# A change to a kernel

A Trainium2 kernel in raw Bass. Each change is traced through the code before it is run; then its result is given, and at the end why.

## The inputs

From the reference program:

~~~python
kernel_name = 'mk_macaron_d2_jaxref_r8_4f1001'
~~~

The reference program's inputs, by name, type and shape:

~~~text
L0_attn_hidden_states: float32 [4, 1024, 256]
L0_attn_Wq: float32 [2048, 256]
L0_attn_bq: float32 [2048]
L0_attn_Wk: float32 [512, 256]
L0_attn_bk: float32 [512]
L0_attn_Wv: float32 [512, 256]
L0_attn_bv: float32 [512]
L0_attn_Wo: float32 [256, 2048]
L0_ffn_weight: float32 [256, 256]
L0_ffn_bias: float32 [256]
L1_attn_w_qkv: float32 [256, 6144]
L1_attn_w_out: float32 [2048, 256]
L1_ffn_Wr: float32 [256, 1]
L1_ffn_br: float32 [1]
L1_ffn_W1: float32 [256, 1024]
L1_ffn_b1: float32 [1024]
L1_ffn_W2: float32 [1024, 256]
L1_ffn_b2: float32 [256]
~~~

## The kernel

This version passes the check below. Parts that the changes do not touch are left out, as marked.

~~~python
import concourse.bass as bass
from concourse import mybir
from contextlib import ExitStack
F32 = mybir.dt.float32
F32R = mybir.dt.float32r
BF16 = mybir.dt.bfloat16
ALU = mybir.AluOpType
ACT = mybir.ActivationFunctionType
AX = mybir.AxisListType
P = 128
B, S, D = 4, 1024, 256
KT = D // P
TB = S // P
NT = B * TB
H, HD = 16, 128
KVH = 4
GQ = H // KVH
CH = 512
NC = S // CH
TC = CH // P
# ... lines 21 to 28 left out
def split3(nc, out, ah, al, bh, bl, start, stop):
    nc.tensor.matmul(out, al, bh, start=start, stop=False)
    nc.tensor.matmul(out, ah, bh, start=False, stop=False)
    return nc.tensor.matmul(out, ah, bl, start=False, stop=stop)
FIRST, MID, LAST, TAIL, AHEAD = "first", "mid", "last", "tail", "ahead"
class Shared:
    def __init__(self, nc, ctx):
        def sb(name, shape, dt):
            return ctx.enter_context(nc.sbuf_tensor(name, shape, dt))
        self.x = sb("x_resident", [P, NT, D], F32)
        self.ident = sb("ident", [P, P], F32)
# ... lines 40 to 45 left out
        self.stats = sb("ln_stats", [P, LNT, 6], F32)
# ... lines 47 to 49 left out
        self.rstd = sb("ln_rstd", [P, LNT], F32)
        self.nc = nc
        self.sems = []
    def sem(self, name):
        self.sems.append(self.nc.alloc_semaphore(name=name))
        return self.sems[-1]
# ... lines 56 to 61 left out
        def sb(name, shape, dt):
            return ctx.enter_context(nc.sbuf_tensor(name, shape, dt))
# ... lines 64 to 70 left out
        ps_s = ctx.enter_context(nc.psum_tensor("ps_s", [P, D], F32))
        s_x, s_w, s_id, s_v, s_t = (sh.sem(n) for n in ("u_x", "u_w", "u_ident", "u_dve", "u_pe"))
# ... lines 73 to 122 left out
def aggregate(nc, dve, sh, s_mv, g, n=TB):
    mean_e, m2_e, mean_o, m2_o = (sh.stats[:, 0:n, i] for i in (1, 2, 4, 5))
    nc.vector.tensor_tensor(sh.agg[:, 0, 0:n], mean_e, mean_o, ALU.subtract).then_inc(s_mv, 1)
    nc.vector.tensor_tensor(sh.agg[:, 1, 0:n], mean_e, mean_o, ALU.add).then_inc(s_mv, 1)
    nc.vector.tensor_tensor(sh.agg[:, 2, 0:n], m2_e, m2_o, ALU.add)
    dve.wait_ge(s_mv, 5 * g + 2)
    nc.vector.scalar_tensor_tensor(sh.agg[:, 3, 0:n], sh.agg[:, 0, 0:n], 0.25, sh.agg[:, 0, 0:n],
                                   ALU.mult, ALU.mult).then_inc(s_mv, 1)
    nc.vector.tensor_scalar(sh.mean[:, 0:n], sh.agg[:, 1, 0:n], 0.5, None, ALU.mult).then_inc(s_mv, 1)
    dve.wait_ge(s_mv, 5 * g + 3)
    nc.vector.scalar_tensor_tensor(sh.var[:, 0:n], sh.agg[:, 2, 0:n], 1.0 / D, sh.agg[:, 3, 0:n],
                                   ALU.mult, ALU.add).then_inc(s_mv, 1)
def layernorm_tile(nc, sh, out, x_tile, j):
    return nc.vector.tensor_scalar(out, x_tile, sh.mean[:, j:j + 1], sh.rstd[:, j:j + 1], ALU.subtract, ALU.mult)
def x_tile(sh, t):
    return sh.x[:, bass.ds(t, 1), :].rearrange("p a d -> p (a d)")
# ... lines 139 to 141 left out
        def sb(name, shape, dt):
            return ctx.enter_context(nc.sbuf_tensor(f"{tag}_{name}", shape, dt))
        xn = sb("xn", [P, G, D], F32)
        amax = sb("amax", [P, G], F32)
        scale = sb("scale", [P, 2, G], F32)
# ... lines 147 to 151 left out
        ps_t = [ctx.enter_context(nc.psum_tensor(f"{tag}_ps_t{i}", [P, 4, KT, P], BF16)) for i in range(2)]
# ... lines 153 to 276 left out
        self.stats, self.mv, self.eps, self.rstd = (sh.sem(f"{tag}_{n}") for n in ("stats", "mv", "eps", "rstd"))
def ln_statistics(nc, dve, sh, ln, g, tile0, n=TB):
    for j in range(n):
        nc.vector.bn_stats(sh.stats[:, j, :], x_tile(sh, tile0 + j)).then_inc(ln.stats, 1)
    dve.wait_ge(ln.stats, g * n + n)
    aggregate(nc, dve, sh, ln.mv, g, n)
def ln_rstd(nc, pool, sh, ln, g, n=TB):
    pool.wait_ge(ln.mv, 5 * g + 5)
    nc.gpsimd.tensor_tensor(sh.rstd[:, 0:n], sh.var[:, 0:n], sh.eps[:, 0:n], ALU.add).then_inc(ln.eps, 1)
    pool.wait_ge(ln.eps, g + 1)
    nc.gpsimd.tensor_tensor(sh.rstd[:, 0:n], sh.rstd[:, 0:n], sh.mhalf[:, 0:n], ALU.pow).then_inc(ln.rstd, 1)
def linear_attention_phase(nc, sh, kv_w, kv_b, q_w, out_w):
# ... lines 289 to 294 left out
    with ExitStack() as ctx:
        def sb(name, shape, dt):
            return ctx.enter_context(nc.sbuf_tensor(f"li_{name}", shape, dt))
        def pair(name, shape):
            return sb(f"{name}_hi", shape, F32R), sb(f"{name}_lo", shape, F32R)
        def sem(name):
            return sh.sem(f"li_{name}")
        xn = sb("xn", [P, TB, D], F32)
        xh, xl = pair("xnT", [P, KT, S])
        wh, wl = pair("wkv", [P, KT, 2 * KV])
# ... lines 305 to 315 left out
        bias = sb("bias", [P, 2, 2], F32)
        norm = sb("norm", [P, TC], F32)
        rnorm = sb("rnorm", [P, TC], F32)
        zero = sb("zero", [P, KT * HD], F32)
        ps_a = [ctx.enter_context(nc.psum_tensor(f"li_ps_a{i}", [P, 2 * CH], F32)) for i in range(2)]
        ps_y = ctx.enter_context(nc.psum_tensor("li_ps_y", [P, 4, CH], F32))
        ln = Ln(sh, "li")
        s_w, s_wh, s_wl, s_ones, s_xn, s_xT, s_xh, s_xl = (sem(n) for n in (
            "w", "wh", "wl", "ones", "xn", "xT", "xh", "xl"))
        s_kv, s_z, s_u, s_e, s_phik = (sem(n) for n in ("kv", "z", "u", "e", "phik"))
        s_kh, s_kl, s_vh, s_vl = (sem(n) for n in ("kh", "kl", "vh", "vl"))
# ... lines 327 to 331 left out
        s_q, s_uq, s_eq, s_f, s_ph, s_pl, s_y, s_norm, s_rn, s_x = (sem(n) for n in (
            "q", "uq", "eq", "f", "ph", "pl", "y", "norm", "rn", "x"))
# ... lines 334 to 338 left out
        def values(kv, t):
            return kv[:, t, KV:].rearrange("p (a b) -> p a b", a=2)[:, :, 0:2 * HD]
        def steps(eng, b, step, after=None):
# ... lines 342 to 509 left out
            def normalise(b, c):
                dve.wait_ge(ln.rstd, b + 1)
                for j in range(c * TC, (c + 1) * TC):
                    last = layernorm_tile(nc, sh, xn[:, j, :], x_tile(sh, b * TB + j), j)
                last.then_inc(s_xn, 1)
# ... lines 515 to 668 left out
def routed_ffn_phase(nc, sh, tag, a):
    JUNK = 4
    with ExitStack() as ctx:
        def sb(name, shape, dt):
            return ctx.enter_context(nc.sbuf_tensor(f"{tag}_{name}", shape, dt))
        def pair(name, shape):
            return sb(f"{name}_hi", shape, F32R), sb(f"{name}_lo", shape, F32R)
        def sem(name):
            return sh.sem(f"{tag}_{name}")
        xn = sb("xn", [P, NT, D], F32)
        w_raw = sb("w_raw", [P, KT * DFF], F32)
        w1h, w1l = pair("w1", [P, KT, DFF])
        w2h, w2l = pair("w2", [P, FT, D])
        zero = sb("zero", [P, KT * DFF // 4], F32)
# ... lines 683 to 688 left out
        before = sb("before", [P, P], F32)
# ... lines 690 to 694 left out
        nmax = sb("nmax", [P, B], F32)
# ... lines 696 to 703 left out
        half = sb("half", [P, NC, TC, D], F32)
# ... lines 705 to 711 left out
        ps_r = [ctx.enter_context(nc.psum_tensor(f"{tag}_ps_r{i}", [P, S], F32)) for i in range(2)]
        ps_t = [ctx.enter_context(nc.psum_tensor(f"{tag}_ps_t{i}", [P, 4, P], F32)) for i in range(2)]
        ps_f = ctx.enter_context(nc.psum_tensor(f"{tag}_ps_f", [P, KT, TOPK], F32))
        ps_z = ctx.enter_context(nc.psum_tensor(f"{tag}_ps_z", [P, 2, TB], F32))
        ln = Ln(sh, tag)
        s_w1, s_w2, s_small, s_const, s_io, s_wsplit = (sem(n) for n in ("w1", "w2", "small", "const", "io", "wsplit"))
        s_xn, s_dot, s_l, s_r, s_nm, s_cnt, s_cmp, s_rank, s_sel, s_hot = (sem(n) for n in (
            "xn", "dot", "l", "r", "nm", "cnt", "cmp", "rank", "sel", "hot"))
        s_half = sem("half")
        s_part, s_col = sem("part"), sem("col")
        s_e, s_es, s_z, s_zs, s_zi, s_wt = (sem(n) for n in ("e", "es", "z", "zs", "zi", "wt"))
        s_f, s_fh, s_fl, s_t, s_hotT = (sem(n) for n in ("f", "fh", "fl", "t", "hotT"))
        s_h, s_g, s_gh, s_gl, s_o, s_ob, s_oh, s_ol, s_y, s_x = (sem(n) for n in (
# ... lines 725 to 729 left out
        def _(sp):
# ... lines 731 to 738 left out
        def _(pool):
# ... lines 740 to 751 left out
            def add_half(b):
                for c in range(NC):
                    pool.wait_ge(s_half, NC * b + c + 1)
                    at = slice(b * TB + TC * c, b * TB + TC * c + TC)
                    last = nc.gpsimd.tensor_tensor(sh.x[:, at, :], half[:, c], sh.x[:, at, :], ALU.add)
                last.then_inc(s_x, 1)
            def split(raw, high, low, count):
                n = zero.shape[1]
                for i in range(4):
                    nc.gpsimd.tensor_tensor(high[:, i * n:(i + 1) * n], raw[:, i * n:(i + 1) * n], zero[:],
                                            ALU.add).then_inc(s_wsplit, 1)
                pool.wait_ge(s_wsplit, count + 4)
                nc.gpsimd.tensor_tensor(low, raw[:], high.bitcast(F32), ALU.subtract).then_inc(s_wsplit, 1)
# ... lines 765 to 777 left out
        def _(dve):
# ... lines 779 to 798 left out
            def compare(b):
# ... lines 800 to 805 left out
                for j in range(TB):
                    t = b * TB + j
                    own = logit[:, t:t + 1]
# ... lines 809 to 833 left out
            def gathered(b):
                bt = slice(b * TB, (b + 1) * TB)
                at = (slice(None), slice(None), slice(b * TOPK, (b + 1) * TOPK))
# ... lines 837 to 864 left out
            for k in range(FT):
                dve.wait_ge(s_gh, k + 1)
                nc.vector.tensor_tensor(gl[:, k, :], g[:, k % 2, :], gh[:, k, :].bitcast(F32), ALU.subtract).then_inc(s_gl, 1)
            dve.wait_ge(s_wt, B)
            def output(b):
                dve.wait_ge(s_o, b + 1)
                if b >= 2:
                    dve.wait_ge(s_ol, b - 1)
                nc.vector.tensor_tensor(o[:, b % 2, :], ps_t[b % 2][:].rearrange("p a b -> p (a b)")[:, 0:D], b2[:],
                                        ALU.add).then_inc(s_ob, 1)
                dve.wait_ge(s_oh, b + 1)
                nc.vector.tensor_tensor(ol[:, b % 2, :], o[:, b % 2, :], oh[:, b % 2, :].bitcast(F32),
                                        ALU.subtract).then_inc(s_ol, 1)
            def scatter(b):
                for j in range(TB):
# ... lines 880 to 882 left out
                    src = ps_r[j // 4][:, (j % 4) * D:(j % 4 + 1) * D]
                    last = nc.vector.scalar_tensor_tensor(sh.x[:, t, :], src, weight[:, t:t + 1], sh.x[:, t, :],
# ... lines 885 to 894 left out
        def _(act):
            def rows(b):
                bt = slice(b * TB, (b + 1) * TB)
                act.wait_ge(s_nm, b + 1)
                nc.scalar.activation(ex[:, bt], logit[:, bt], ACT.Exp, bias=nmax[:, b:b + 1]).then_inc(s_e, 1)
                act.wait_ge(s_f, b + 1)
                nc.scalar.activation(fh[:, :, b * TOPK:(b + 1) * TOPK], ps_f[:], ACT.Copy).then_inc(s_fh, 1)
                for c in range(2):
                    act.wait_ge(s_t, 2 * b + c + 1)
                    nc.scalar.activation(hotT[:, b * TB + 4 * c:b * TB + 4 * c + 4, :], ps_t[c][:], ACT.Copy).then_inc(s_hotT, 1)
            def halve(b):
                for c in range(NC):
                    act.wait_ge(s_xn, TB * b + TC * c + TC)
                    if b:
                        act.wait_ge(s_x, b)
                    at = slice(b * TB + TC * c, b * TB + TC * c + TC)
                    nc.scalar.activation(half[:, c], xn[:, at, :], ACT.Copy, scale=0.5).then_inc(s_half, 1)
# ... lines 912 to 916 left out
            for k in range(FT):
# ... lines 918 to 920 left out
                nc.scalar.activation(g[:, k % 2, :], ps_r[(k % 4) // 2][:, (k % 2) * CH:(k % 2 + 1) * CH], ACT.Gelu,
                                     bias=b1[:, k:k + 1]).then_inc(s_g, 1)
                act.wait_ge(s_g, k + 1)
                nc.scalar.activation(gh[:, k, :], g[:, k % 2, :], ACT.Copy).then_inc(s_gh, 1)
            for b in range(B):
# ... lines 926 to 928 left out
                nc.scalar.activation(oh[:, b % 2, :], o[:, b % 2, :], ACT.Copy).then_inc(s_oh, 1)
        @block.tensor
        def _(pe):
            pe.wait_ge(s_const, 5 + TB)
            def rows(b):
# ... lines 934 to 976 left out
            for k in range(FT):
                if k >= 4:
                    pe.wait_ge(s_g, k - 3)
                out = ps_r[(k % 4) // 2][:, (k % 2) * CH:(k % 2 + 1) * CH]
                for i in range(KT):
                    last = split3(nc, out, w1h[:, i, k * P:(k + 1) * P], w1l[:, i, k * P:(k + 1) * P], fh[:, i, :], fl[:, i, :],
# ... lines 983 to 986 left out
            def output(b):
                if b >= 2:
                    pe.wait_ge(s_ob, b - 1)
                out = ps_t[b % 2][:].rearrange("p a b -> p (a b)")[:, 0:D]
                rs = slice(b * TOPK, (b + 1) * TOPK)
                for k in range(FT):
                    if b == 0:
                        pe.wait_ge(s_gl, k + 1)
                    last = split3(nc, out, gh[:, k, rs], gl[:, k, rs], w2h[:, k, :], w2l[:, k, :],
                                  start=(k == 0), stop=(k == FT - 1))
                last.then_inc(s_o, 1)
            def scatter(b):
                pe.wait_ge(s_ol, b + 1)
# ... lines 1000 to 1004 left out
                    nc.tensor.matmul(out, hotT[:, t, :], ol[:, b % 2, :], start=True, stop=False)
                    last = nc.tensor.matmul(out, hotT[:, t, :], oh[:, b % 2, :], start=False, stop=True)
                    if j % 2:
                        last.then_inc(s_y, 1)
            output(0)
            for b in range(B):
# ... lines 1011 to 1038 stand in the diff
        def pair(name, shape):
# ... lines 1040 to 1054 stand in the diff
        rsum = sb("row_sum", [P, 2, TB], F32)
        rinv = sb("row_inv", [P, 2, TB], F32)
        ps_s = [ctx.enter_context(nc.psum_tensor(f"at_ps_s{i}", [P, S], F32)) for i in range(2)]
        ps_t = ctx.enter_context(nc.psum_tensor("at_ps_t", [P, 4, P], F32))
        ps_o = ctx.enter_context(nc.psum_tensor("at_ps_o", [P, CH], F32))
# ... lines 1060 to 1229 stand in the diff
                                                negate=True).then_inc(s_max, 1)
# ... lines 1231 to 1372 stand in the diff
        setup_phase(nc, sh, a["x"], a["ffn_w"], a["ffn_b"])
        quant_ffn_phase(nc, sh, "qa")
        linear_attention_phase(nc, sh, a["lin_kv_w"], a["lin_kv_b"], a["lin_q_w"], a["lin_out_w"])
        sh.recycle()
        quant_ffn_phase(nc, sh, "qb")
        routed_ffn_phase(nc, sh, "fa", a)
# ... lines 1379 to 1381 left out
def kernel(**inputs):
    import numpy as np
    import concourse.bacc as bacc
    from concourse.bass_utils import run_bass_kernel_spmd as run
# ... lines 1386 to 1388 left out
    arrays = {
        "x": tr("L0_attn_hidden_states").reshape(B * S, D),
        "ffn_w": tr("L0_ffn_weight"),
        "ffn_b": tr("L0_ffn_bias"),
        "lin_kv_w": kv_w.reshape(2 * KVH * HD, KT, P).transpose(2, 1, 0).reshape(P, KT * 2 * KVH * HD),
        "lin_kv_b": np.concatenate([tr("L0_attn_bk"), tr("L0_attn_bv")]),
        "lin_q_w": np.concatenate([
            tr("L0_attn_Wq").reshape(H, HD, KT, P).transpose(0, 3, 2, 1).reshape(H, P, KT * HD),
            tr("L0_attn_bq").reshape(H, HD, 1)], axis=2),
        "lin_out_w": tr("L0_attn_Wo").reshape(D, KVH, GQ, HD).transpose(1, 3, 2, 0).reshape(KVH, HD, GQ * D),
# ... lines 1399 to 1417 left out
~~~

## The check

Each version is built for the chip and then run in the instruction-level simulator with its race detector on. The run must end, and the outputs must be finite and agree with the reference within bounds. A version can fail by a data race, a semaphore race, a deadlock, NaN or inf, wrong values, a read of memory that it has not written, or a refusal by the build. The simulator fills memory that was never written with NaN and refuses most reads of bytes that still belong to an earlier tile.

## Change 1, to the kernel above

~~~diff
--- before.py
+++ after.py
@@ -1011,28 +1011,45 @@
                 if b < B - 1:
                     output(b + 1)
                 scatter(b)
-JOBS = [(0, "K", 0), (0, "VT", 0), (1, "K", 1), (2, "Y", 0), (3, "Y", 1), (4, "VT", 1),
-        (4, "V", 0), (5, "Q", 0), (5, "V", 1), (6, "Y", 2), (7, "Y", 3), (7, "Q", 1)]
-LATE = {("V", 1)}
-def taken_in(mode, slot, late):
-    return [(bank, kind, part) for bank, at, kind, part in jobs_of(mode)
-            if slot is None or ((kind, part) in LATE) == late and slot == at + late]
-def jobs_of(mode):
-    has_last, has_next = mode in (MID, LAST, TAIL), mode in (FIRST, MID, AHEAD)
-    return [(k % 2, slot, kind, part) for k, (slot, kind, part) in enumerate(JOBS)
-            if (has_last if kind == "Y" else has_next)]
-def bank_before(mode, bank, kind, part):
-    before = {AHEAD: None, FIRST: AHEAD, MID: MID, LAST: MID, TAIL: LAST}[mode]
-    seen = [(b, k, p, 0) for b, _, k, p in jobs_of(mode)]
-    at = seen.index((bank, kind, part, 0))
-    seen = ([(b, k, p, 1) for b, _, k, p in jobs_of(before)] if before else []) + seen[:at]
-    seen = [(k, p, back) for b, k, p, back in seen if b == bank]
-    return seen[-1] if seen else None
-GB = 2
-UNITS = GB * H
+UNITS = B * H
 SC = float(HD) ** -0.5
+RING = 4
+NORM_UNIT, TURN_UNIT = 7, 9
+def attention_jobs():
+    order, place, highs = {}, {}, {}
+    for u in range(-1, UNITS + 1):
+        own, nxt, last = 0 <= u < UNITS, u + 1 < UNITS, u >= 1
+        h = u % H
+        rows = []
+        if nxt:
+            rows += [(0, "K", u + 1, 0, False), (1, "K", u + 1, 1, False)]
+        if last:
+            rows += [(2, "Y", u - 1, 0, False), (3, "Y", u - 1, 1, False)]
+        if own and u // H < B - 1 and TURN_UNIT <= h < TURN_UNIT + 4:
+            rows += [(3, "X", u // H + 1, h - TURN_UNIT, True)]
+        if u % 2 and nxt:
+            rows += [(4, "V", (u + 1) // 2, 0, False)]
+        if u % 2 == 0 and own:
+            rows += [(4, "V", u // 2, 2, False)]
+        if nxt:
+            rows += [(5, "Q", u + 1, 0, False)]
+        if u % 2 and nxt:
+            rows += [(5, "V", (u + 1) // 2, 1, True)]
+        if u % 2 == 0 and own:
+            rows += [(5, "V", u // 2, 3, True)]
+        if last:
+            rows += [(6, "Y", u - 1, 2, False), (7, "Y", u - 1, 3, False)]
+        if nxt:
+            rows += [(7, "Q", u + 1, 1, False)]
+        order[u] = rows
+        for _, kind, v, part, _ in rows:
+            place[kind, v, part] = len(place)
+            if kind != "Y":
+                highs[kind, v, part] = len(highs)
+    return order, place, highs
 def attention_phase(nc, sh, w_in):
     WK, WQ, WV, WO = 0, 1, 2, 3
+    order, place, highs = attention_jobs()
     with ExitStack() as ctx:
         def sb(name, shape, dt):
             return ctx.enter_context(nc.sbuf_tensor(f"at_{name}", shape, dt))
@@ -1040,15 +1057,16 @@
             return sb(f"{name}_hi", shape, F32R), sb(f"{name}_lo", shape, F32R)
         def sem(name):
             return sh.sem(f"at_{name}")
-        xh, xl = pair("xnT", [P, GB, KT, S])
-        wst = sb("w_raw", [P, 4, KT * HD], F32)
-        wh, wl = pair("w", [P, 4, KT * HD])
+        xh, xl = pair("xnT", [P, 2, KT, S])
+        xs = sb("xn", [P, 2, 2 * D], F32)
+        raw = sb("w_raw", [P, RING, KT * HD], F32)
+        wh, wl = pair("w", [P, 3, KT * HD])
+        wvh, wvl = pair("wv", [P, KT, 2 * HD])
         qh, ql = pair("q", [P, S])
         kh, kl = pair("k", [P, 2, S])
-        vT = sb("vT", [P, S], F32)
         zero = sb("zero", [P, D], F32)
-        vh, vl = pair("v", [P, 2, TB, HD])
-        prob = sb("prob", [P, 4, S], F32)
+        vh, vl = pair("v", [P, 2, TB, 2 * HD])
+        prob = sb("prob", [P, 2, S], F32)
         ph, pl = pair("probT", [P, 2, TB, CH])
         oh, ol = pair("oT", [P, CH])
         nmax = sb("neg_max", [P, TB], F32)
@@ -1060,170 +1078,180 @@
         ps_job = [ctx.enter_context(nc.psum_tensor(f"at_ps_job{i}", [P, CH], F32)) for i in range(2)]
         ln = Ln(sh, "at")
         s_zero = sem("zero")
-        s_xn, s_xT, s_xh, s_xl = (sem(n) for n in ("xn", "xT", "xh", "xl"))
-        s_wdma = [sem(f"wdma{i}") for i in range(4)]
-        s_wh, s_wl = ([sem(f"w{n}{i}") for i in range(4)] for n in "hl")
+        s_xn, s_xT, s_xh, s_xl, s_xs = (sem(n) for n in ("xn", "xT", "xh", "xl", "xs"))
+        s_raw = [sem(f"raw{i}") for i in range(RING)]
+        s_wh, s_split = sem("wh"), sem("split")
+        s_w = [sem(f"w{i}") for i in range(4)]
         s_score, s_max, s_exp, s_rinv = (sem(n) for n in ("score", "max", "exp", "rinv"))
         s_pT, s_ph, s_pl = (sem(n) for n in ("pT", "ph", "pl"))
         s_o, s_oh, s_ol = (sem(n) for n in ("o", "oh", "ol"))
-        s_made = {k: sem(f"made_{k}") for k in ("K", "Q", "V", "VT", "Y")}
-        s_high = {k: sem(f"high_{k}") for k in ("K", "Q", "V")}
-        s_taken = {k: sem(f"taken_{k}") for k in ("K", "Q", "V", "VT", "Y")}
-        parts = {"K": 2, "Q": 2, "V": 2, "VT": 2, "Y": 4}
+        s_made, s_high, s_taken = sem("made"), sem("high"), sem("taken")
         block = ctx.enter_context(nc.Block())
-        def unit_of(kind, u):
-            return u - 1 if kind == "Y" else u + 1
-        def sweep(eng, gi, unit):
-            u0 = gi * UNITS
-            unit(FIRST, u0, 0, gi)
-            unit(MID, u0 + 1, 1, gi)
-            for h in range(1, H - 1):
-                for b in range(GB):
-                    unit(MID, u0 + h * GB + b, b, gi)
-            unit(MID, u0 + UNITS - 2, 0, gi)
-            unit(LAST, u0 + UNITS - 1, 1, gi)
-            unit(TAIL, u0 + UNITS, 0, gi)
+        def bank(kind, v, part):
+            return ps_job[place[kind, v, part] % 2]
+        def weight_pieces():
+            yield from ((WK, 0), (WV, 0), (WV, 1), (WQ, 0), (WK, 1), (WQ, 1))
+            for u in range(UNITS):
+                if u + 2 < UNITS:
+                    yield WK, u + 2
+                    if u % 2 == 0:
+                        yield WV, u + 2
+                        yield WV, u + 3
+                yield WO, u
+                if u + 2 < UNITS:
+                    yield WQ, u + 2
         @block.sync
         def _(sp):
-            def load(h, part, n):
-                if n is not None:
-                    sp.wait_ge(s_wl[part], n)
-                sp.dma_start(wst[:, part, :], w_in[bass.ds(h, 1), :, part * D:(part + 1) * D]
-                             .rearrange("a p d -> p (a d)")).then_inc(s_wdma[part], 16)
-            for part in (WK, WV, WQ, WO):
-                load(0, part, None)
-            for h in range(1, H):
-                for part in (WK, WV, WQ, WO):
-                    load(h, part, h)
-            for h in range(0, H):
-                for part in (WK, WV, WQ, WO):
-                    load(h, part, h + H)
+            for n, (part, v) in enumerate(weight_pieces()):
+                if n >= RING:
+                    sp.wait_ge(s_split, n - RING + 1)
+                sp.dma_start(raw[:, n % RING, :], w_in[v % H, :, part * D:(part + 1) * D]).then_inc(s_raw[n % RING], 16)
         @block.gpsimd
         def _(pool):
-            def split(part, n, used, count):
-                pool.wait_ge(s_wdma[part], 16 * n + 16)
-                if count is not None:
-                    pool.wait_ge(used, count)
-                nc.gpsimd.tensor_tensor(wh[:, part, :], wst[:, part, :], zero[:], ALU.add).then_inc(s_wh[part], 1)
-                pool.wait_ge(s_wh[part], n + 1)
-                nc.gpsimd.tensor_tensor(wl[:, part, :], wst[:, part, :], wh[:, part, :].bitcast(F32),
-                                        ALU.subtract).then_inc(s_wl[part], 1)
             nc.gpsimd.memset(zero[:], 0.0).then_inc(s_zero, 1)
             pool.wait_ge(s_zero, 1)
-            for gi in range(0, 2):
-                ln_rstd(nc, pool, sh, ln, gi, GB * TB)
-                n = gi * H
-                split(WK, n, None, None)
-                split(WV, n, None, None)
-                split(WQ, n, None, None)
-                split(WO, n, None, None)
-                for h in range(1, H):
-                    m = gi * H + h
-                    done = GB * m
-                    split(WK, m, s_made["K"], parts["K"] * done)
-                    split(WV, m, s_made["VT"], parts["VT"] * done)
-                    split(WQ, m, s_made["Q"], parts["Q"] * done)
-                    split(WO, m, s_made["Y"], parts["Y"] * done)
+            ln_rstd(nc, pool, sh, ln, 0)
+            zero3 = zero[:].rearrange("p (k d) -> p k d", k=KT)
+            for n, (part, v) in enumerate(weight_pieces()):
+                pool.wait_ge(s_raw[n % RING], 16 * (n // RING) + 16)
+                if part == WV:
+                    hi, lo = (w[:, :, (v % 2) * HD:(v % 2 + 1) * HD] for w in (wvh, wvl))
+                    src, nil = raw[:, n % RING, :].rearrange("p (k d) -> p k d", k=KT), zero3
+                    if v >= 2:
+                        pool.wait_ge(s_made, place["V", v // 2 - 1, 3] + 1)
+                else:
+                    at = min(part, 2)
+                    hi, lo, src, nil = wh[:, at, :], wl[:, at, :], raw[:, n % RING, :], zero[:]
+                    if v >= 1:
+                        kind, last = {WK: ("K", 1), WQ: ("Q", 1), WO: ("Y", 3)}[part]
+                        pool.wait_ge(s_made, place[kind, v - 1, last] + 1)
+                nc.gpsimd.tensor_tensor(hi, src, nil, ALU.add).then_inc(s_wh, 1)
+                pool.wait_ge(s_wh, n + 1)
+                nc.gpsimd.tensor_tensor(lo, src, hi.bitcast(F32), ALU.subtract).then_inc(s_w[part], 1)
+                pool.wait_ge(s_w[part], v + 1)
+                nc.gpsimd.sem_inc(s_split, 1)
+                if part == WK and v - 2 >= 0 and (v - 2) % H == NORM_UNIT and v // H < B - 1:
+                    ln_rstd(nc, pool, sh, ln, v // H + 1)
         @block.scalar
         def _(act):
             def probT_high(u, i, half):
                 act.wait_ge(s_pT, 2 * TB * u + 2 * i + half + 1)
                 nc.scalar.activation(ph[:, i // TC, 4 * half:4 * half + 4, (i % TC) * P:(i % TC + 1) * P],
                                      ps_t[:], ACT.Copy).then_inc(s_ph, 1)
-            def job_high(mode, u, parity, slot, late=False):
-                for bank, kind, part in taken_in(mode, slot, late):
-                    if kind == "Y":
+            def job_high(u, slot, late=False):
+                for at, kind, v, part, behind in order[u]:
+                    if kind == "Y" or behind != late or slot not in (None, at + late):
                         continue
-                    v = unit_of(kind, u)
-                    vpar = 1 - parity
-                    act.wait_ge(s_made[kind], parts[kind] * v + part + 1)
-                    src = ps_job[bank][:]
-                    if kind == "VT":
-                        nc.scalar.activation(vT[:, part * CH:(part + 1) * CH], src, ACT.Copy).then_inc(s_taken[kind], 1)
-                    elif kind == "K":
-                        nc.scalar.activation(kh[:, vpar, part * CH:(part + 1) * CH], src, ACT.Copy).then_inc(s_high[kind], 1)
+                    act.wait_ge(s_made, place[kind, v, part] + 1)
+                    src = bank(kind, v, part)[:]
+                    if kind == "K":
+                        nc.scalar.activation(kh[:, v % 2, part * CH:(part + 1) * CH], src, ACT.Copy).then_inc(s_high, 1)
                     elif kind == "Q":
-                        nc.scalar.activation(qh[:, part * CH:(part + 1) * CH], src, ACT.Copy, scale=SC).then_inc(s_high[kind], 1)
+                        nc.scalar.activation(qh[:, part * CH:(part + 1) * CH], src, ACT.Copy, scale=SC).then_inc(s_high, 1)
+                    elif kind == "V":
+                        nc.scalar.activation(vh[:, v % 2, 2 * part:2 * part + 2, :].rearrange("p a b -> p (a b)"),
+                                             src, ACT.Copy).then_inc(s_high, 1)
                     else:
-                        nc.scalar.activation(vh[:, vpar, TC * part:TC * part + TC, :].rearrange("p a b -> p (a b)"),
-                                             src, ACT.Copy).then_inc(s_high[kind], 1)
+                        nc.scalar.activation(xh[:, v % 2, :, 2 * P * part:2 * P * (part + 1)],
+                                             src.rearrange("p (k t) -> p k t", k=KT), ACT.Copy).then_inc(s_high, 1)
             def out_high(u, half):
                 act.wait_ge(s_o, 2 * u + half + 1)
                 nc.scalar.activation(oh[:], ps_o[:], ACT.Copy).then_inc(s_oh, 1)
-            def unit(mode, u, parity, gi):
-                has_last, has_own = mode != FIRST, mode != TAIL
+            def unit(u):
+                has_last, has_own = u >= 1, u < UNITS
                 for slot in range(TB):
                     back, i = (u - 1, slot + TB - 2) if slot < 2 else (u, slot - 2)
                     turned = has_last if slot < 2 else has_own
                     if turned:
                         probT_high(back, i, 0)
-                    job_high(mode, u, parity, slot, late=True)
+                    job_high(u, slot, late=True)
                     if turned:
                         probT_high(back, i, 1)
                     if has_own:
                         act.wait_ge(s_max, TB * u + slot + 1)
-                        nc.scalar.activation(prob[:, slot % 4, :], ps_s[slot % 2][:], ACT.Exp, bias=nmax[:, slot:slot + 1],
-                                             accum_out=rsum[:, parity, slot:slot + 1]).then_inc(s_exp, 1)
+                        nc.scalar.activation(prob[:, slot % 2, :], ps_s[slot % 2][:], ACT.Exp, bias=nmax[:, slot:slot + 1],
+                                             accum_out=rsum[:, u % 2, slot:slot + 1]).then_inc(s_exp, 1)
                     if slot in (1, 5) and has_last:
                         out_high(u - 1, slot // TC)
-                    job_high(mode, u, parity, slot)
-            for gi in range(0, 2):
-                for c in range(NC * GB):
-                    act.wait_ge(s_xT, NC * GB * gi + c + 1)
-                    nc.scalar.activation(xh[:, c // NC, :, (c % NC) * CH:(c % NC + 1) * CH],
-                                         ps_s[c % 2][:].rearrange("p (k t) -> p k t", k=KT), ACT.Copy).then_inc(s_xh, 1)
-                job_high(AHEAD, gi * UNITS - 1, 1, None)
-                sweep(act, gi, unit)
+                    job_high(u, slot)
+            for c in range(NC):
+                act.wait_ge(s_xT, c + 1)
+                nc.scalar.activation(xh[:, 0, :, c * CH:(c + 1) * CH], ps_s[c][:].rearrange("p (k t) -> p k t", k=KT),
+                                     ACT.Copy).then_inc(s_xh, 1)
+            job_high(-1, None)
+            job_high(-1, None, late=True)
+            for u in range(UNITS + 1):
+                unit(u)
         @block.vector
         def _(dve):
             def probT_low(u, i, half):
                 dve.wait_ge(s_ph, 2 * TB * u + 2 * i + half + 1)
                 at = (slice(None), i // TC, slice(4 * half, 4 * half + 4), slice((i % TC) * P, (i % TC + 1) * P))
                 nc.vector.tensor_tensor(pl[at], ps_t[:], ph[at].bitcast(F32), ALU.subtract).then_inc(s_pl, 1)
-            def job_low(mode, u, parity, slot, gi, late=False):
-                for bank, kind, part in taken_in(mode, slot, late):
-                    if kind == "VT":
+            def job_low(u, slot, late=False):
+                for at, kind, v, part, behind in order[u]:
+                    if behind != late or slot not in (None, at + late):
                         continue
-                    v = unit_of(kind, u)
-                    vpar = 1 - parity
-                    src = ps_job[bank][:]
+                    src = bank(kind, v, part)[:]
                     if kind == "Y":
-                        dve.wait_ge(s_made[kind], parts[kind] * v + part + 1)
+                        dve.wait_ge(s_made, place[kind, v, part] + 1)
                         for j in range(2):
                             tile = 2 * part + j
-                            xt = x_tile(sh, gi * GB * TB + vpar * TB + tile)
-                            last = nc.vector.scalar_tensor_tensor(xt, src[:, j * D:(j + 1) * D], rinv[:, vpar, tile:tile + 1],
+                            xt = sh.x[:, v // H * TB + tile, :]
+                            last = nc.vector.scalar_tensor_tensor(xt, src[:, j * D:(j + 1) * D], rinv[:, v % 2, tile:tile + 1],
                                                                   xt, ALU.mult, ALU.add)
-                        last.then_inc(s_taken[kind], 1)
+                        last.then_inc(s_taken, 1)
                         continue
-                    dve.wait_ge(s_high[kind], parts[kind] * v + part + 1)
+                    dve.wait_ge(s_high, highs[kind, v, part] + 1)
                     if kind == "K":
-                        at_ = (slice(None), vpar, slice(part * CH, (part + 1) * CH))
-                        nc.vector.tensor_tensor(kl[at_], src, kh[at_].bitcast(F32), ALU.subtract).then_inc(s_taken[kind], 1)
+                        at_ = (slice(None), v % 2, slice(part * CH, (part + 1) * CH))
+                        nc.vector.tensor_tensor(kl[at_], src, kh[at_].bitcast(F32), ALU.subtract).then_inc(s_taken, 1)
                     elif kind == "Q":
                         at_ = (slice(None), slice(part * CH, (part + 1) * CH))
                         nc.vector.scalar_tensor_tensor(ql[at_], src, SC, qh[at_].bitcast(F32), ALU.mult,
-                                                       ALU.subtract).then_inc(s_taken[kind], 1)
-                    else:
-                        at_ = (slice(None), vpar, slice(TC * part, TC * part + TC))
+                                                       ALU.subtract).then_inc(s_taken, 1)
+                    elif kind == "V":
+                        at_ = (slice(None), v % 2, slice(2 * part, 2 * part + 2))
                         nc.vector.tensor_tensor(vl[at_].rearrange("p a b -> p (a b)"), src,
                                                 vh[at_].rearrange("p a b -> p (a b)").bitcast(F32),
-                                                ALU.subtract).then_inc(s_taken[kind], 1)
+                                                ALU.subtract).then_inc(s_taken, 1)
+                    else:
+                        at_ = (slice(None), v % 2, slice(None), slice(2 * P * part, 2 * P * (part + 1)))
+                        nc.vector.tensor_tensor(xl[at_], src.rearrange("p (k t) -> p k t", k=KT), xh[at_].bitcast(F32),
+                                                ALU.subtract).then_inc(s_taken, 1)
             def out_low(u, half):
                 dve.wait_ge(s_oh, 2 * u + half + 1)
                 nc.vector.tensor_tensor(ol[:], ps_o[:], oh[:].bitcast(F32), ALU.subtract).then_inc(s_ol, 1)
-            def inverse(u, parity, half):
+            def inverse(u, half):
                 dve.wait_ge(s_exp, TB * u + TC * half + TC)
-                at = (slice(None), parity, slice(TC * half, TC * half + TC))
+                at = (slice(None), u % 2, slice(TC * half, TC * half + TC))
                 nc.vector.reciprocal(rinv[at], rsum[at]).then_inc(s_rinv, 1)
-            def unit(mode, u, parity, gi):
-                has_last, has_own = mode != FIRST, mode != TAIL
+            def next_norm(u, slot):
+                b, h = u // H + 1, u % H
+                if b >= B:
+                    return
+                if h == NORM_UNIT:
+                    nc.vector.bn_stats(sh.stats[:, slot, :], sh.x[:, b * TB + slot, :]).then_inc(ln.stats, 1)
+                if h == NORM_UNIT + 1 and slot == 0:
+                    dve.wait_ge(ln.stats, TB * b + TB)
+                    aggregate(nc, dve, sh, ln.mv, b)
+                if TURN_UNIT <= h < TURN_UNIT + 4 and slot < 2:
+                    part = h - TURN_UNIT
+                    tile = 2 * part + slot
+                    if part == 0 and slot == 0:
+                        dve.wait_ge(ln.rstd, b + 1)
+                    if part >= 2 and slot == 0:
+                        dve.wait_ge(s_made, place["X", b, part - 2] + 1)
+                    layernorm_tile(nc, sh, xs[:, part % 2, slot * D:(slot + 1) * D], sh.x[:, b * TB + tile, :],
+                                   tile).then_inc(s_xs, 1)
+            def unit(u):
+                has_last, has_own = u >= 1, u < UNITS
                 for slot in range(TB):
                     back, i = (u - 1, slot + TB - 2) if slot < 2 else (u, slot - 2)
                     turned = has_last if slot < 2 else has_own
                     if turned:
                         probT_low(back, i, 0)
-                    job_low(mode, u, parity, slot, gi, late=True)
+                    job_low(u, slot, late=True)
                     if has_own:
                         dve.wait_ge(s_score, TB * u + slot + 1)
                         nc.vector.tensor_reduce(nmax[:, slot:slot + 1], ps_s[slot % 2][:], AX.X, ALU.max,
@@ -1231,142 +1259,143 @@
                     if turned:
                         probT_low(back, i, 1)
                     if slot == 0 and has_last:
-                        inverse(u - 1, 1 - parity, 1)
+                        inverse(u - 1, 1)
                     if slot == 4 and has_own:
-                        inverse(u, parity, 0)
+                        inverse(u, 0)
                     if slot == 2 and has_last:
                         dve.wait_ge(s_rinv, 2 * u)
                     if slot in (1, 5) and has_last:
                         out_low(u - 1, slot // TC)
-                    job_low(mode, u, parity, slot, gi)
-            for gi in range(0, 2):
-                tile0 = gi * GB * TB
-                ln_statistics(nc, dve, sh, ln, gi, tile0, GB * TB)
-                def normalise(c):
-                    for j in range(TC):
-                        last = layernorm_tile(nc, sh, prob[:, c, j * D:(j + 1) * D], x_tile(sh, tile0 + c * TC + j), c * TC + j)
-                    last.then_inc(s_xn, 1)
-                def input_low(c):
-                    dve.wait_ge(s_xh, NC * GB * gi + c + 1)
-                    at = (slice(None), c // NC, slice(None), slice((c % NC) * CH, (c % NC + 1) * CH))
-                    nc.vector.tensor_tensor(xl[at], ps_s[c % 2][:].rearrange("p (k t) -> p k t", k=KT),
-                                            xh[at].bitcast(F32), ALU.subtract).then_inc(s_xl, 1)
-                dve.wait_ge(ln.rstd, gi + 1)
-                normalise(0)
-                normalise(1)
-                for c in range(2, NC * GB):
-                    input_low(c - 2)
-                    normalise(c)
-                input_low(NC * GB - 2)
-                input_low(NC * GB - 1)
-                job_low(AHEAD, gi * UNITS - 1, 1, None, gi)
-                sweep(dve, gi, unit)
+                    job_low(u, slot)
+                    next_norm(u, slot)
+            ln_statistics(nc, dve, sh, ln, 0, 0)
+            dve.wait_ge(ln.rstd, 1)
+            for c in range(NC):
+                for j in range(TC):
+                    last = layernorm_tile(nc, sh, prob[:, c, j * D:(j + 1) * D], sh.x[:, c * TC + j, :], c * TC + j)
+                last.then_inc(s_xn, 1)
+            for c in range(NC):
+                dve.wait_ge(s_xh, c + 1)
+                at = (slice(None), 0, slice(None), slice(c * CH, (c + 1) * CH))
+                nc.vector.tensor_tensor(xl[at], ps_s[c][:].rearrange("p (k t) -> p k t", k=KT),
+                                        xh[at].bitcast(F32), ALU.subtract).then_inc(s_xl, 1)
+            job_low(-1, None)
+            job_low(-1, None, late=True)
+            for u in range(UNITS + 1):
+                unit(u)
         @block.tensor
         def _(pe):
-            def job(mode, u, parity, slot):
-                for bank, at, kind, part in jobs_of(mode):
+            def job(u, slot):
+                for at, kind, v, part, _ in order[u]:
                     if slot not in (None, at):
                         continue
-                    v = unit_of(kind, u)
-                    vpar = 1 - parity
-                    before = bank_before(mode, bank, kind, part)
-                    if before:
-                        k2, p2, back = before
-                        pe.wait_ge(s_taken[k2], parts[k2] * unit_of(k2, u - back) + p2 + 1)
-                    out = ps_job[bank][:]
-                    if kind in ("K", "Q", "VT"):
-                        wpart = {"K": WK, "Q": WQ, "VT": WV}[kind]
-                        if vpar == 0 and part == 0:
-                            pe.wait_ge(s_wl[wpart], v // GB + 1)
+                    n = place[kind, v, part]
+                    if n >= 2:
+                        pe.wait_ge(s_taken, n - 1)
+                    out = bank(kind, v, part)[:]
+                    if kind in ("K", "Q"):
+                        wpart, xpar = {"K": WK, "Q": WQ}[kind], v // H % 2
+                        if part == 0:
+                            pe.wait_ge(s_w[wpart], v + 1)
+                        if kind == "K" and part == 0 and v % H == 0 and v:
+                            pe.wait_ge(s_taken, place["X", v // H, 3] + 1)
                         for k in range(KT):
                             last = split3(nc, out, wh[:, wpart, k * HD:(k + 1) * HD], wl[:, wpart, k * HD:(k + 1) * HD],
-                                          xh[:, vpar, k, part * CH:(part + 1) * CH], xl[:, vpar, k, part * CH:(part + 1) * CH],
+                                          xh[:, xpar, k, part * CH:(part + 1) * CH], xl[:, xpar, k, part * CH:(part + 1) * CH],
                                           start=(k == 0), stop=(k == KT - 1))
                     elif kind == "V":
-                        pe.wait_ge(s_taken["VT"], 2 * v + part + 1)
-                        for j in range(TC):
-                            last = nc.tensor.transpose(out[:, j * P:(j + 1) * P],
-                                                       vT[:, part * CH + j * P:part * CH + (j + 1) * P], sh.ident[:])
+                        xpar = 2 * v // H % 2
+                        if part == 0:
+                            pe.wait_ge(s_w[WV], 2 * v + 2)
+                        for j in range(2):
+                            ts = slice((2 * part + j) * P, (2 * part + j + 1) * P)
+                            for k in range(KT):
+                                last = split3(nc, out[:, j * 2 * HD:(j + 1) * 2 * HD], xh[:, xpar, k, ts], xl[:, xpar, k, ts],
+                                              wvh[:, k, :], wvl[:, k, :], start=(k == 0), stop=(k == KT - 1))
+                    elif kind == "X":
+                        pe.wait_ge(s_xs, TB * (v - 1) + 2 * part + 2)
+                        for j in range(2):
+                            for k in range(KT):
+                                last = nc.tensor.transpose(out[:, k * 2 * P + j * P:k * 2 * P + (j + 1) * P],
+                                                           xs[:, part % 2, j * D + k * P:j * D + (k + 1) * P], sh.ident[:])
                     else:
                         if part % 2 == 0:
                             pe.wait_ge(s_ol, 2 * v + part // 2 + 1)
-                        if vpar == 0 and part == 0:
-                            pe.wait_ge(s_wl[WO], v // GB + 1)
+                        if part == 0:
+                            pe.wait_ge(s_w[WO], v + 1)
                         for j in range(2):
                             at_ = slice((2 * (part % 2) + j) * P, (2 * (part % 2) + j + 1) * P)
                             last = split3(nc, out[:, j * D:(j + 1) * D], oh[:, at_], ol[:, at_],
-                                          wh[:, WO, :], wl[:, WO, :], start=True, stop=True)
-                    last.then_inc(s_made[kind], 1)
-            def scores(u, parity, i):
+                                          wh[:, 2, :], wl[:, 2, :], start=True, stop=True)
+                    last.then_inc(s_made, 1)
+            def scores(u, i):
                 if i % TC == 0:
-                    pe.wait_ge(s_taken["Q"], 2 * u + i // TC + 1)
-                if i == 0:
-                    pe.wait_ge(s_taken["K"], 2 * u + 2)
+                    pe.wait_ge(s_taken, place["Q", u, i // TC] + 1)
                 at = slice(i * P, (i + 1) * P)
                 for c in range(NC):
                     ks = slice(c * CH, (c + 1) * CH)
-                    last = split3(nc, ps_s[i % 2][:, ks], qh[:, at], ql[:, at], kh[:, parity, ks], kl[:, parity, ks],
+                    last = split3(nc, ps_s[i % 2][:, ks], qh[:, at], ql[:, at], kh[:, u % 2, ks], kl[:, u % 2, ks],
                                   start=True, stop=True)
                 last.then_inc(s_score, 1)
             def turn(u, i, half):
                 for j in range(4):
                     kt = 4 * half + j
-                    last = nc.tensor.transpose(ps_t[:, j, :], prob[:, i % 4, kt * P:(kt + 1) * P], sh.ident[:])
+                    last = nc.tensor.transpose(ps_t[:, j, :], prob[:, i % 2, kt * P:(kt + 1) * P], sh.ident[:])
                 last.then_inc(s_pT, 1)
-            def values(u, parity, half, kt):
-                last = split3(nc, ps_o[:], vh[:, parity, kt, :], vl[:, parity, kt, :],
+            def values(u, half, kt):
+                ds = slice((u % 2) * HD, (u % 2 + 1) * HD)
+                last = split3(nc, ps_o[:], vh[:, u // 2 % 2, kt, ds], vl[:, u // 2 % 2, kt, ds],
                               ph[:, half, kt, :], pl[:, half, kt, :], start=(kt == 0), stop=(kt == TB - 1))
                 if kt == TB - 1:
                     last.then_inc(s_o, 1)
-            def unit(mode, u, parity, gi):
-                has_last, has_own = mode != FIRST, mode != TAIL
-                def values_part(slot, j):
-                    if slot < 2 and has_last:
-                        values(u - 1, 1 - parity, 0, 2 * (slot + 2) + j)
-                    elif 2 <= slot < 6 and has_last:
-                        if slot == 2 and j == 0:
-                            pe.wait_ge(s_pl, 2 * TB * u)
-                            pe.wait_ge(s_ol, 2 * u - 1)
-                        values(u - 1, 1 - parity, 1, 2 * (slot - 2) + j)
-                    elif slot >= 6 and has_own:
-                        if slot == 6 and j == 0:
-                            pe.wait_ge(s_pl, 2 * TB * u + 2 * TC)
-                            pe.wait_ge(s_taken["V"], 2 * u + 2)
-                            if has_last:
-                                pe.wait_ge(s_ol, 2 * u)
-                        values(u, parity, 0, 2 * (slot - 6) + j)
+            def values_part(u, slot, j):
+                if slot < 2 and u >= 1:
+                    if slot == 0 and j == 0:
+                        pe.wait_ge(s_taken, place["V", (u - 1) // 2, 3] + 1)
+                    values(u - 1, 0, 2 * (slot + 2) + j)
+                elif 2 <= slot < 6 and u >= 1:
+                    if slot == 2 and j == 0:
+                        pe.wait_ge(s_pl, 2 * TB * u)
+                        pe.wait_ge(s_ol, 2 * u - 1)
+                    values(u - 1, 1, 2 * (slot - 2) + j)
+                elif slot >= 6 and u < UNITS:
+                    if slot == 6 and j == 0:
+                        pe.wait_ge(s_pl, 2 * TB * u + 2 * TC)
+                        pe.wait_ge(s_taken, place["V", u // 2, 1] + 1)
+                        if u >= 1:
+                            pe.wait_ge(s_ol, 2 * u)
+                    values(u, 0, 2 * (slot - 6) + j)
+            def unit(u):
+                has_last, has_own = u >= 1, u < UNITS
                 for slot in range(TB):
                     back, i = (u - 1, slot + TB - 2) if slot < 2 else (u, slot - 2)
                     turned = has_last if slot < 2 else has_own
                     if turned:
                         pe.wait_ge(s_exp, TB * back + i + 1)
-                        if slot >= 3 or has_last:
+                        if 2 * TB * back + 2 * i:
                             pe.wait_ge(s_pl, 2 * TB * back + 2 * i)
                         turn(back, i, 0)
                     if has_own:
-                        if slot >= 2 or has_last:
+                        if TB * u + slot >= 2:
                             pe.wait_ge(s_exp, TB * u + slot - 1)
-                        scores(u, parity, slot)
-                    values_part(slot, 0)
+                        scores(u, slot)
+                    values_part(u, slot, 0)
                     if turned:
                         pe.wait_ge(s_pl, 2 * TB * back + 2 * i + 1)
                         turn(back, i, 1)
-                    values_part(slot, 1)
-                    job(mode, u, parity, slot)
-            for gi in range(0, 2):
-                for c in range(NC * GB):
-                    pe.wait_ge(s_xn, NC * GB * gi + c + 1)
-                    if c >= 2:
-                        pe.wait_ge(s_xl, NC * GB * gi + c - 1)
-                    for j in range(TC):
-                        for k in range(KT):
-                            last = nc.tensor.transpose(ps_s[c % 2][:, k * CH + j * P:k * CH + (j + 1) * P],
-                                                       prob[:, c, j * D + k * P:j * D + (k + 1) * P], sh.ident[:])
-                    last.then_inc(s_xT, 1)
-                pe.wait_ge(s_xl, NC * GB * gi + NC)
-                job(AHEAD, gi * UNITS - 1, 1, None)
-                pe.wait_ge(s_xl, NC * GB * gi + NC * GB)
-                sweep(pe, gi, unit)
+                    values_part(u, slot, 1)
+                    job(u, slot)
+            for c in range(NC):
+                pe.wait_ge(s_xn, c + 1)
+                for j in range(TC):
+                    for k in range(KT):
+                        last = nc.tensor.transpose(ps_s[c][:, k * CH + j * P:k * CH + (j + 1) * P],
+                                                   prob[:, c, j * D + k * P:j * D + (k + 1) * P], sh.ident[:])
+                last.then_inc(s_xT, 1)
+            pe.wait_ge(s_xl, NC)
+            job(-1, None)
+            for u in range(UNITS + 1):
+                unit(u)
 def build(nc, a, out):
     with ExitStack() as ctx:
         sh = Shared(nc, ctx)
~~~

### Trace

1. The hunks, in order.
 - The job tables become `attention_jobs()`, with `order`, `place`, `highs`; jobs K, Q, V, X, Y alternate over two `ps_job` banks.
 - Buffers: `xs`, `raw`, `wvh/wvl` are new; `vT` goes; `v` doubles; `prob` falls from 4 rows to 2.
 - Semaphores: one `s_made`, `s_high`, `s_taken` for all kinds, and one `s_wh` for all parts; `s_raw[4]`, `s_split`, `s_w[4]`, `s_xs` are new.
 - sync and gpsimd: a ring of weight pieces, split into high and low halves.
 - scalar, vector: `job_high` and `job_low` read `order[u]`; `next_norm` is new; the prologue makes two job calls for u = -1.
 - tensor: V is a direct matmul, X transposes the next batch, and every job waits on `s_taken`.

2. Space. In KiB per partition: x 32, xnT 32, xs 4, raw 4, w 6, wv 4, q 8, k 16, zero 1, v 32, prob 8, probT 64, oT 4, which is 215. The old version gives 205 the same way. The Trainium skill's SBUF page gives 224 active and about 208 usable after the DMA-descriptor scratch. The builder's construction, where the scratch would be set, is in lines left out, so a refusal is possible but not settled by printed lines.

3. Weight ring. Piece n waits `s_split >= n - 3`, and `s_split` rises only after `pool.wait_ge(s_w[part], v + 1)`, so the low half has read the raw slot. For n = 4, slot 0 waits for 1. Pieces per kind come in ascending v: WV gives 0, 1, then 2, 3 at u = 0, so its count is v + 1. Each raw slot has its own DMA semaphore, with one DMA in flight. This closes.

4. Operands. V's weights are `wvh[:, k, :]`, 256 columns; two outputs of 256 fill one 512-column bank. The two j groups are accumulated one after the other, so a second start clears bits after the first group is finished. The high, low and zero views in the WV split have shapes [128, 2, 128]. No GpSimd operand is in PSUM. Legal.

5. X. Batch 1 statistics at h = 7 use tiles 8 to 15, untouched since the earlier phase until batch 1's Y. `aggregate` waits 16. `ln_rstd` sits after the WK piece with v - 2 = 7, and `xs` part 2 waits for the PE to have made part 0. PE X part 0 waits `s_xs >= 2`; batch 1 ends at 8. xh parity 1 was free for batch 1. For batch 2 it overwrites parity 0, last used by batch 0 much earlier. Closed.

6. Steady order of `s_taken`. In u = 1 the rows run K, K, Y, Y, V(4), Q(5), V late(5), Y(6), Y(7), Q(7). The vector engine takes a late row at the start of slot 6, after Q at the end of slot 5 and before Y at the end of slot 6. X, late from 3, comes before V of slot 4. This agrees with `place`, so `s_taken >= n - 1` means that job n - 2, the former holder of the bank, was taken.

7. Does the prologue keep that order? For u = -1, Python gives u % 2 = 1, so order[-1] is K part 0, K part 1, V(0,0), Q part 0, V(0,1) late, Q part 1. Their places are 0, 1, 2, 3, 4, 5; banks are 0, 1, 0, 1, 0, 1. The PE issues all six in this order, with slot None.

8. Scalar and vector do it differently. `job_high(-1, None)` skips any row with `behind != late`, so it does K, K, V00, Q0, Q1; then `late=True` does V01. `job_low` is the same. Is it a deadlock? PE's Q1, n = 5, waits `s_taken >= 4`, met by K, K, V00, Q0. Scalar's Q1 then passes `s_made >= 6` and raises `s_high` to 5; V01 raises it to 6. Vector's Q1 waits `highs` 5 + 1 = 6 and passes; V01 waits 5. No deadlock.

9. The counts now. Vector's Q1 low raises `s_taken` to 5; only V01 low raises it to 6. V01 low reads `ps_job[0]`. The next PE job is K of unit 1, part 0: n = 6, bank 0, with `pe.wait_ge(s_taken, n - 1)`, that is 5. The fifth increment is Q1's, on bank 1. So the wait that should guard V01's bank passes before V01's read.

10. Does another PE wait cover it? In unit 0, slot 0, `turned` is false and `TB * u + slot >= 2` is false. `scores(0, 0)` waits for place of Q part 0 plus 1 = 4. `values_part(0, 0, ...)` does nothing. The K job waits `s_w[WK] >= 2`; that split is piece 4, held only by K0's `s_made >= 2` and the ring, neither depending on V01 low. The X wait needs v % H == 0 and does not apply to v = 1. Nothing orders it.

11. Do the engines meet? Scalar's V01 copy is ordered, because vector's Q1 needs `s_high >= 6`. After Q1 low, the vector engine goes straight to V01 low while the PE is released for bank 0. The matmul with `start=True` writes the same bank and quadrants. The PSUM page of the Trainium skill says that a TensorE write and a VectorE read of one bank and quadrant at once collide and are not arbitrated. Later waits (`place["V", 0, 1] + 1` = 5 for the values) are reached too late to protect the bank.

12. Remaining places. The score start at i = 4 waits 6, which covers Q1. `prob` with two rows: Exp of slot i follows `s_max`, hence the scores of slot i. Those are issued after both turns of i - 2 (the second turn precedes them in slot order), and PE matmuls complete in order. This closes. `rinv` and `rsum` use u % 2 as before.

13. Ranked: the bank 0 overlap between V01's low read and unit 1's first K matmul is unordered on every schedule and comes at the start of the attention phase. It would also spoil values, but the race is met first. A space refusal remains the rival. The forecast is a data race on PSUM.

Verdict before the run: it fails with a data race (chance of passing: 5 in 100).

### Result

The version failed with a data race.

~~~text
PsumBankConflict: PSUM bank conflict (core 0): PE WRITE(at_ps_job0) and the earlier DVE READ(at_ps_job0) both use PSUM bank 6, partitions 0-31, and nothing orders them: the earlier instruction is DVE instruction #1797 and engine PE is only synchronized with DVE instructions through #1796.
Prior Instruction I-13003 : DVE TensorTensor wait:S[at_high]>=5 out=[dt.float32r@at_v_lo_set+512:[[4096, 128], [1, 512]]] in=[dt.float32@at_ps_job0_set:[[512, 128], [1, 512]], dt.float32@at_v_hi_set+512:[[4096, 128], [1, 512]]] op=AluOpType.subtract  update:S[at_taken]++1
Current Instruction I-18369 :  PE Matmult wait:S[at_w0]>=2 out=[dt.float32@at_ps_job0_set:[[512, 128], [1, 512]]] in=[dt.float32r@at_xnT_hi_set:[[4096, 128], [1, 512]], dt.float32r@at_w_lo_set:[[768, 128], [1, 128]]] start_tensor_calc=True stop_tensor_calc=False tile_size=(128, 128) tile_position=(0, 0) 
~~~

## Trying a fix

Step 9: V01 low, the DVE TensorTensor waiting `at_high` >= 5, is the increment of `s_taken` to 6, while PE's first K matmul of unit 1 (`at_w0` >= 2) needs 5. The repair makes the prologue take V01 before Q1, as `place` and `highs` count, in both `job_high` and `job_low`.

~~~diff
--- before.py
+++ after.py
@@ -1141,5 +1141,5 @@
             def job_high(u, slot, late=False):
                 for at, kind, v, part, behind in order[u]:
-                    if kind == "Y" or behind != late or slot not in (None, at + late):
+                    if kind == "Y" or (slot is not None and (behind != late or slot != at + late)):
                         continue
                     act.wait_ge(s_made, place[kind, v, part] + 1)
@@ -1180,5 +1180,4 @@
                                      ACT.Copy).then_inc(s_xh, 1)
             job_high(-1, None)
-            job_high(-1, None, late=True)
             for u in range(UNITS + 1):
                 unit(u)
@@ -1191,5 +1190,5 @@
             def job_low(u, slot, late=False):
                 for at, kind, v, part, behind in order[u]:
-                    if behind != late or slot not in (None, at + late):
+                    if slot is not None and (behind != late or slot != at + late):
                         continue
                     src = bank(kind, v, part)[:]
@@ -1281,5 +1280,4 @@
                                         xh[at].bitcast(F32), ALU.subtract).then_inc(s_xl, 1)
             job_low(-1, None)
-            job_low(-1, None, late=True)
             for u in range(UNITS + 1):
                 unit(u)
~~~

With slot None all six rows run once, in PE's order, so increment 5 of `s_taken` is V01's and 6 is Q1's. The K job's wait for 5 then covers bank 0. The filter for numbered slots is unchanged, totals stay the same, and no space is added. PE's Q1 needs only four taken jobs, so no cycle arises. The remaining risk is a fault in X, the weight ring or the batch change that this early race hid; the counts there close on recount. Chance of passing: 88 in 100.

The patched version passed the check.

The pass confirms that taking V01 before Q1 closes this race, and that no second fault showed behind it; the patched version was not run on a chip. The patch cures the fault: no wait is added, and numbered slots run as before. It gives up only the late place of V01 in the prologue. A single PE wait for `s_taken` >= 6 before unit 1's first K is another place to mend. The two filters were not tested apart.

## Why change 1 failed

The deciding rule comes from the code: a wait for a shared count proves a job taken only if that job must be among the increments that the wait counts. Here the waits are computed from `place`, and taking the jobs in `place` order ensures it. The old kernel took all its prologue rows in list order, because `taken_in` ignored the late flag when `slot` was None, and it counted per kind. A chip could be harmed too, where the two accesses overlap in time: by the PSUM page of the Trainium skill, colliding readers mostly get wrong data.

The trace in hindsight. The forecast before the first run was right, by the right cause. Step 9 decided it, and steps 7, 8 and 10 supply counts that hold on a recount.

Step 12 has a false reason: "the second turn precedes them in slot order". In `unit`, `scores(u, slot)` comes between `turn(back, i, 0)` and `turn(back, i, 1)`. The two-row `prob` is protected instead on the scalar engine, where `probT_high(back, i, 1)` waits for the second turn's `s_pT` before the Exp.

Step 1 says that every job waits on `s_taken`; under `if n >= 2` the jobs at places 0 and 1 do not, which changes nothing in the verdict.

Step 2 left space open on unprinted lines; its sums, 215 and 205, hold. The results settle it: the failing version built and ran, and the patched version, which adds no buffer, passed.

To carry over. When separate per-kind semaphores are merged into one count indexed by a job's place, check for each wait that the job it guards must be among the increments it counts, in the prologue calls as well as in the steady loop. Taking the jobs in exactly the order of their places is the simple way to ensure it.
